# A change to a kernel

A Trainium2 kernel in raw Bass for eight cores. Each change is traced through the code before it is run; then its result is given, and at the end why.

## The inputs

From the reference program:

~~~python
kernel_name = 'mk_recurrent_d1_jaxref_2048_e7dc9e'
def setup_inputs(seed: int = 0):
    np.random.seed(seed)
    _w = jnp.asarray
    def _L0_attn_setup():
        import jax, jax.numpy as jnp
        import numpy as np
        import math
        DIM = 2048
        NUM_HEADS = 32
        HEAD_DIM = DIM // NUM_HEADS
        SEQ_LEN = 2048
        BATCH = 2
        ROPE_BASE = 10000.0
        def apply_rope(inputs, positions):
            head_dim = inputs.shape[-1]
            fraction = 2.0 * jnp.arange(head_dim // 2, dtype=inputs.dtype) / head_dim
            timescale = ROPE_BASE ** fraction
            sinusoid = positions[:, None] / timescale[None, None, :]
            sinusoid = sinusoid[..., None]
            sin = jnp.sin(sinusoid)
            cos = jnp.cos(sinusoid)
            first, second = jnp.split(inputs, 2, axis=-1)
            return jnp.concatenate([first * cos - second * sin, second * cos + first * sin], axis=-1)
        key = jax.random.key(seed)
        ks = jax.random.split(key, 9)
        s = 0.02
        inp = {'x': jax.random.normal(ks[0], (BATCH, SEQ_LEN, DIM), dtype=jnp.float32), 'wq_w': jax.random.normal(ks[1], (DIM, DIM), dtype=jnp.float32) * s, 'wq_b': jnp.zeros((DIM,), dtype=jnp.float32), 'wk_w': jax.random.normal(ks[2], (DIM, DIM), dtype=jnp.float32) * s, 'wk_b': jnp.zeros((DIM,), dtype=jnp.float32), 'wv_w': jax.random.normal(ks[3], (DIM, DIM), dtype=jnp.float32) * s, 'wv_b': jnp.zeros((DIM,), dtype=jnp.float32), 'wo_w': jax.random.normal(ks[4], (DIM, DIM), dtype=jnp.float32) * s, 'wo_b': jnp.zeros((DIM,), dtype=jnp.float32)}
        return inp
    _L0_attn_in = _L0_attn_setup()
    def _L0_ffn_setup():
        import jax, jax.numpy as jnp
        import numpy as np
        EPS = 1e-08
        def _quantize(w):
            gamma = jnp.mean(jnp.abs(w))
            return jnp.clip(jnp.round(w / (gamma + EPS)), -1.0, 1.0)
        def _bitlinear(x, w):
            return jnp.matmul(x, _quantize(w).T)
        key = jax.random.key(seed)
        k1, k2, k3, k4 = jax.random.split(key, 4)
        d, h = (2048, 5632)
        x = jax.random.normal(k1, (4, 2048, d), dtype=jnp.float32)
        w1 = jax.random.normal(k2, (h, d), dtype=jnp.float32)
        w2 = jax.random.normal(k3, (h, d), dtype=jnp.float32)
        w3 = jax.random.normal(k4, (d, h), dtype=jnp.float32)
        return {'x': x, 'w1': w1, 'w2': w2, 'w3': w3}
    _L0_ffn_in = _L0_ffn_setup()
    _d = {
        "L0_attn_x": _L0_attn_in["x"],
        "L0_attn_wq_w": _L0_attn_in["wq_w"],
        "L0_attn_wq_b": _L0_attn_in["wq_b"],
        "L0_attn_wk_w": _L0_attn_in["wk_w"],
        "L0_attn_wk_b": _L0_attn_in["wk_b"],
        "L0_attn_wv_w": _L0_attn_in["wv_w"],
        "L0_attn_wv_b": _L0_attn_in["wv_b"],
        "L0_attn_wo_w": _L0_attn_in["wo_w"],
        "L0_attn_wo_b": _L0_attn_in["wo_b"],
        "L0_ffn_w1": _L0_ffn_in["w1"],
        "L0_ffn_w2": _L0_ffn_in["w2"],
        "L0_ffn_w3": _L0_ffn_in["w3"],
    }
    _x0 = _d["L0_attn_x"]
    _d["L0_attn_x"] = jax.random.normal(jax.random.fold_in(jax.random.key(seed), 1), (8, 2048, 2048), dtype=_x0.dtype)
    del _x0
    return _d
~~~

## The kernel

This version passes the check below. Parts that the changes do not touch are left out, as marked.

~~~python
import contextlib
import math
import numpy as np
import ml_dtypes
import concourse.bass as bass
import concourse.mybir as mybir
from concourse.bass_utils import run_bass_kernel_spmd
F32 = mybir.dt.float32
BF16 = mybir.dt.bfloat16
AF = mybir.ActivationFunctionType
ALU = mybir.AluOpType
AX = mybir.AxisListType
class Cfg:
    def __init__(self, L=2048, NH=32, H=5632):
        self.L = L
        self.NH = NH
        self.HD = 64
        self.D = NH * self.HD
        self.H = H
        self.LT = L // 128
        self.DT = self.D // 128
        self.HT = H // 128
        self.OC = self.D // 512
        self.QB = L // 512
def build_nc(cfg: Cfg):
    L, D, H, NH = cfg.L, cfg.D, cfg.H, cfg.NH
    LT, DT, HT, OC, QB = cfg.LT, cfg.DT, cfg.HT, cfg.OC, cfg.QB
    NPR = NH // 2
    NSG = NPR // 4
    HH = HT // 2
    nc = bass.Bass("TRN2", target_bir_lowering=False, detect_race_conditions=False)
    es = contextlib.ExitStack()
    x_in = nc.dram_tensor("x", [L, D], F32, kind="ExternalInput")
    wqk = nc.dram_tensor("wqk", [NPR * 128, DT * 256], F32, kind="ExternalInput")
    wv = nc.dram_tensor("wv", [OC * 128, DT * 512], F32, kind="ExternalInput")
    wo = nc.dram_tensor("wo", [OC * 128, DT * 512], F32, kind="ExternalInput")
    w1 = nc.dram_tensor("w1", [H, D], F32, kind="ExternalInput")
    w2 = nc.dram_tensor("w2", [H, D], F32, kind="ExternalInput")
    w3 = nc.dram_tensor("w3", [H, D], F32, kind="ExternalInput")
    bqk_c = nc.dram_tensor("bqk", [128, 2 * NPR], F32, kind="ExternalInput")
    bv_c = nc.dram_tensor("bv", [1, D], F32, kind="ExternalInput")
    bo_c = nc.dram_tensor("bo", [1, D], F32, kind="ExternalInput")
    tab_c = nc.dram_tensor("tab_c", [NPR * 128, 2 * L], BF16, kind="ExternalInput")
    cst_c = nc.dram_tensor("cst_c", [128, 320], BF16, kind="ExternalInput")
    sel_c = nc.dram_tensor("sel_c", [128, 2], F32, kind="ExternalInput")
    out_t = nc.dram_tensor("out", [L, D], F32, kind="ExternalOutput")
    ctx_sc = nc.dram_tensor("ctx_sc", [D, L], BF16, kind="Internal")
    s_sc = nc.dram_tensor("s_sc", [L, D], BF16, kind="Internal")
    hid_sc = nc.dram_tensor("hid_sc", [LT * 128, HT * 128], BF16, kind="Internal")
    def SEM(n):
        return es.enter_context(nc.semaphore(n))
    TOP = nc.sbuf_top
    X_SZ = DT * L * 2
    V_SZ = 4 * LT * 192 * 2
    O_XNT = (TOP - (X_SZ + 2 * V_SZ + 94208)) // 64 * 64
    O_V0 = O_XNT + X_SZ
    O_V1 = O_V0 + V_SZ
    O_WQK = O_V1 + V_SZ
    O_WV = O_WQK + 16384
    O_QK = O_WV + 16384
    O_ROPE = O_QK + 16384
    O_TAB = O_ROPE + 12288
    O_EXP = O_TAB + 8192
    O_CS = O_EXP + 6144
    O_R = O_CS + 4096
    O_CTX = O_R + 2048
    O_GAM = O_CTX + 4096
    assert O_GAM + 8192 <= TOP
    nc.sbuf_top = O_XNT
    def SB(n, sh, dt):
        return es.enter_context(nc.sbuf_tensor(n, sh, dt))
    def AT(n, sh, dt, off):
        return nc.alloc_sbuf_tensor_at(n, sh, dt, offset=off)
# ... lines 74 to 76 left out
    bvb = SB("bvb", [128, 512], BF16)
# ... lines 78 to 80 left out
    nm, nx, lnx, selx, mex = small[:, 12:16], small[:, 16:18], small[:, 18:19], small[:, 20:22], small[:, 22:24]
    negm = [small[:, 24:26], small[:, 26:28]]
# ... lines 83 to 86 left out
    XNT = AT("XNT", [128, DT * L], BF16, O_XNT)
    V = [AT("V0", [128, 4 * LT * 192], BF16, O_V0), AT("V1", [128, 4 * LT * 192], BF16, O_V1)]
# ... lines 89 to 91 left out
    Wqk = [AT(f"Wqk{i}", [128, DT * 256], BF16, O_WQK + 8192 * i) for i in range(2)]
    Wv = AT("Wv", [128, DT * 512], BF16, O_WV)
    qT = [AT(f"qT{i}", [128, L], BF16, O_QK + 8192 * i) for i in range(2)]
    kT = [AT(f"kT{i}", [128, L], BF16, O_QK + 8192 * i + 4096) for i in range(2)]
    qe = [AT(f"qe{i}", [128, 1024], BF16, O_ROPE + 2048 * i) for i in range(2)]
    qs = [AT(f"qs{i}", [128, 1024], BF16, O_ROPE + 4096 + 2048 * i) for i in range(2)]
    sq = [AT(f"sq{i}", [128, 1024], BF16, O_ROPE + 8192 + 2048 * i) for i in range(2)]
    tab = AT("tab", [128, 2 * L], BF16, O_TAB)
    expb = [AT(f"expb{i}", [128, 1024], BF16, O_EXP + 2048 * i) for i in range(3)]
    cs = AT("cs", [128, 1024], F32, O_CS)
    rr = AT("rr", [128, 512], F32, O_R)
    ctxo = [AT(f"ctxo{i}", [128, 512], BF16, O_CTX + 1024 * i) for i in range(QB)]
    gch = [AT(f"gch{i}", [128, 1024], F32, O_GAM + 4096 * i) for i in range(2)]
    wos = [AT("wo0", [128, DT * 512], BF16, O_WV), AT("wo1", [128, DT * 512], BF16, O_V0)]
# ... lines 106 to 127 left out
    with contextlib.ExitStack() as ps_a:
        sc = [ps_a.enter_context(nc.psum_tensor(f"sc{i}", [128, 1024], F32)) for i in range(2)]
        psc = ps_a.enter_context(nc.psum_tensor("psc", [128, 1024], F32))
        R = [ps_a.enter_context(nc.psum_tensor(f"ring{i}", [128, 512], F32)) for i in range(2)]
    with contextlib.ExitStack() as ps_b:
        pstr = [ps_b.enter_context(nc.psum_tensor(f"pstr{i}", [128, 1024], BF16)) for i in range(4)]
    with contextlib.ExitStack() as ps_c:
        px1 = [ps_c.enter_context(nc.psum_tensor(f"px1_{i}", [128, 512], F32)) for i in range(4)]
        px2 = [ps_c.enter_context(nc.psum_tensor(f"px2_{i}", [128, 512], F32)) for i in range(4)]
    with contextlib.ExitStack() as ps_d:
        po = [ps_d.enter_context(nc.psum_tensor(f"po{i}", [128, 1024], F32)) for i in range(4)]
    d_cst, d_sel, d_bqk = SEM("d_cst"), SEM("d_sel"), SEM("d_bqk")
    d_x = [SEM(f"d_x{i}") for i in range(3)]
    d_tab = SEM("d_tab")
    d_wqk = [SEM("d_wqk0"), SEM("d_wqk1")]
    d_wv, d_bv = SEM("d_wv"), SEM("d_bv")
    d_sw = [SEM("d_swap0"), SEM("d_swap1")]
    d_g = [SEM("d_gamma0"), SEM("d_gamma1")]
    d_ctx = [SEM(f"d_ctx_st{i}") for i in range(QB)]
    d_wo = [SEM("d_wo0"), SEM("d_wo1")]
# ... lines 148 to 160 left out
    p_it = SEM("p_item")
    a_qk, v_ro, g_sq = SEM("a_qk_evicted"), SEM("v_rope"), SEM("g_square")
    v_v, v_nr, v_nx, a_ln, v_sel = SEM("v_v"), SEM("v_norm"), SEM("v_normmax"), SEM("a_lognorm"), SEM("v_sel")
    a_m, v_neg = SEM("a_bound"), SEM("v_bound")
    p_sc, a_ex, v_mk, p_av = SEM("p_scores"), SEM("a_exp"), SEM("v_masked"), SEM("p_context")
    v_cs, a_r, v_cx = SEM("v_ctx_copied"), SEM("a_reciprocal"), SEM("v_ctx")
# ... lines 167 to 172 left out
    STEPS = [(p, qb, kt) for p in range(NPR) for qb in range(QB) for kt in range(4 * qb + 4)]
    NT = len(STEPS)
    SPP = NT // NPR
    NB = NPR * QB
    MK = [0]
    for (p, qb, kt) in STEPS:
        MK.append(MK[-1] + (1 if kt >= 4 * qb else 0))
    BLK_END = {t: p * QB + qb for t, (p, qb, kt) in enumerate(STEPS) if kt == 4 * qb + 3}
    NMM = {"q": DT, "k": DT, "v": DT, "o": DT, "n": 2, "m": 1, "g": 1}
    ITEMS, BANK, PREV = [], [], []
    user = [-1, -1]
    longs = [0]
    def new_item(kind, a, b):
        if NMM[kind] == DT:
            bank = longs[0] % 2
            longs[0] += 1
        else:
            bank = longs[0] % 2
        ITEMS.append((kind, a, b))
        BANK.append(bank)
        PREV.append(user[bank])
        user[bank] = len(ITEMS) - 1
        return len(ITEMS) - 1
    STARTUP = []
    def startup_item(kind, a, b):
        STARTUP.append((kind, a, b, new_item(kind, a, b)))
# ... lines 199 to 213 left out
    startup_item("n", 0, 3)
    startup_item("m", 0, 0)
    CHUNK = [[] for _ in range(NT)]
    ENDS = [[] for _ in range(NT + 8)]
    def place(item, m, t):
        if CHUNK[t] and CHUNK[t][-1][0] == item:
            CHUNK[t][-1] = (item, CHUNK[t][-1][1], m + 1)
        else:
            CHUNK[t].append((item, m, m + 1))
        if m + 1 == NMM[ITEMS[item][0]]:
            ENDS[t].append(item)
    def fill(base, seq, inside, steps):
        tot = DT * len(seq) + sum(NMM[i[0]] for i in inside.values())
        k = 0
        for s in seq:
            item = new_item(*s)
            for m in range(DT):
                place(item, m, base + k * steps // tot)
                k += 1
                if (s, m) in inside:
                    short = new_item(*inside[(s, m)])
                    for mm in range(NMM[inside[(s, m)][0]]):
                        place(short, mm, base + k * steps // tot)
                    k += NMM[inside[(s, m)][0]]
    for p in range(NPR - 1):
        P = p + 1
# ... lines 240 to 246 left out
            fill(p * SPP, qk + [("v", g, vt + j) for j in range(4)], inside, SPP)
        else:
            fill(p * SPP, qk, inside, 27)
            for b, t in ((2, 33), (3, 34)):
                short = new_item("n", P, b)
                place(short, 0, p * SPP + t)
                place(short, 1, p * SPP + t)
# ... lines 254 to 256 left out
    O_IN = 10
# ... lines 258 to 262 left out
    NIT = len(ITEMS)
    IDX = {s: i for i, s in enumerate(ITEMS)}
    ended = [s[3] for s in STARTUP if s[0] != "t"] + [i for ends in ENDS for i in ends] + list(range(
        IDX[("o", 0, O_IN)] if O_IN < LT else IDX[("o", 1, 0)], NIT))
    FIN = {item: i + 1 for i, item in enumerate(ended)}
    assert len(ended) == NIT and len(FIN) == NIT
    QKH = {}
    ORD = {}
# ... lines 271 to 276 left out
        if kind in "qk":
            QKH[4 * a + 2 * (b // 2) + (kind == "k")] = cnt[c]
    ROPE_AT = [[] for _ in range(NT)]
    for p in range(1, NPR):
        for h, s in enumerate((("q", p, 1), ("k", p, 1), ("q", p, 3), ("k", p, 3))):
            t = next(t for t in range(NT) if IDX[s] in ENDS[t])
            ROPE_AT[t + 4].append(4 * p + h)
    SEL_AT = [-1] * NT
    for p in range(1, NPR):
        SEL_AT[(p - 1) * SPP + 37] = p
    NG1 = 2 * HT
    NG = 2 * NG1
    GSTEPS = (NPR - 1) * SPP
    def g_upto(t):
        return min(t, GSTEPS) * NG // GSTEPS
    NW = 2 * HT
    NU = HT * 4
    NP = HT * 4
    NN = 2 * LT
    NK = 2 * NN
    U3 = 4 * (HH + 1)
    def p3_upto(u):
        return max(0, u - U3) * 2 * HT // (NU - U3)
    def gamma_src(j):
        jj = j % NG1
        return (w1, w2)[j // NG1].ap()[(jj // 2) * 128:(jj // 2) * 128 + 128, (jj % 2) * 1024:(jj % 2) * 1024 + 1024]
    def w3_piece(j):
        half, ht, q = j // (2 * HT), (j // 2) % HT, j % 2
        return ht, half * 1024 + q * 512, (w3a, w3b)[half][ht][:, q * 512:(q + 1) * 512]
    def out_slice(n, t):
        return t.ap()[(n % LT) * 128:(n % LT) * 128 + 128, (n // LT) * 1024:(n // LT) * 1024 + 1024]
    def sp_program(e):
        def swap(h):
            s = h % 2
            e.wait_ge(a_qk, QKH[h])
            if h >= 2:
                e.wait_ge(v_ro, 3 * (h - 1))
            for q in range(4):
                e.dma_start(out=qs[s][q * 32:q * 32 + 32, :],
                            in_=qe[s][(q ^ 1) * 32:(q ^ 1) * 32 + 32, :]).then_inc(d_sw[s], 16)
        def tab_load(p):
            if p >= 1:
                e.wait_ge(v_ro, 12 * p)
            e.dma_start(out=tab[:, :], in_=tab_c.ap()[p * 128:(p + 1) * 128, :]).then_inc(d_tab, 16)
        def gamma_load(j):
            if j >= 2:
                e.wait_ge(v_gr, j - 1)
            e.dma_start(out=gch[j % 2][:, :], in_=gamma_src(j)).then_inc(d_g[j % 2], 16)
        def ctx_store(b):
            p, qb = b // QB, b % QB
            e.wait_ge(v_cx, 2 * (b + 1))
            e.dma_start(out=ctx_sc.ap()[p * 128:(p + 1) * 128, qb * 512:(qb + 1) * 512],
                        in_=ctxo[qb][:, :]).then_inc(d_ctx[qb], 16)
        def piece_load(i):
            for qb in range(QB):
                e.wait_ge(d_ctx[qb], 16 * (i + 1))
            e.dma_start(out=piece[i][:, :], in_=ctx_sc.ap()[i * 128:(i + 1) * 128, :]).then_inc(d_pc, 16)
        def s_store(u):
            oc, lt = u // LT, u % LT
            e.wait_ge(v_o, u + 1)
            e.dma_start(out=s_sc.ap()[lt * 128:(lt + 1) * 128, oc * 512:(oc + 1) * 512],
                        in_=stile[u % 4][:, :]).then_inc(d_st[u % 4], 16)
        def w12_load(i):
            if i >= 3:
                e.wait_ge(v_q, 2 * (i - 2))
            e.dma_start(out=stg[i % 3][:, :],
                        in_=(w1, w2)[i % 2].ap()[(i // 2) * 128:(i // 2) * 128 + 128, :]).then_inc(d_stg[i % 3], 16)
        def g3_load(j):
            if j >= 2:
                e.wait_ge(v_g3, j - 1)
            e.dma_start(out=g3[j % 2][:, :], in_=w3.ap()[j * 128:(j + 1) * 128, :]).then_inc(d_g3[j % 2], 16)
        def w3_load(j):
            ht, c0, _ = w3_piece(j)
            if j >= 2:
                e.wait_ge(v_q3, 2 * (j - 1))
            e.dma_start(out=w3s[j % 2][:, :],
                        in_=w3.ap()[ht * 128:(ht + 1) * 128, c0:c0 + 512]).then_inc(d_w3s[j % 2], 16)
        def hid_load(k):
            lt, half = (k // 2) % LT, k % 2
            e.wait_ge(d_hst[lt // 4], 16 * (HH if k == 0 else HT))
            if k < 3:
                e.wait_ge(v_q, 2 * NW)
            else:
                e.wait_ge(p_hc, k - 2)
            e.dma_start(out=hch[k % 3][:, :],
                        in_=hid_sc.ap()[lt * 128:(lt + 1) * 128,
                                        half * HH * 128:(half + 1) * HH * 128]).then_inc(d_hch[k % 3], 16)
        e.dma_start(out=cst[:, :], in_=cst_c.ap()).then_inc(d_cst, 16)
        e.dma_start(out=bqk[:, :], in_=bqk_c.ap()).then_inc(d_bqk, 16)
        e.dma_start(out=sel[:, :], in_=sel_c.ap()).then_inc(d_sel, 16)
        for lt in range(LT):
            if lt >= 3:
                e.wait_ge(v_xc, lt - 2)
            e.dma_start(out=xs[lt % 3][:, :], in_=x_in.ap()[lt * 128:(lt + 1) * 128, :]).then_inc(d_x[lt % 3], 16)
            if lt == 2:
                tab_load(0)
            if lt == 11:
                swap(0)
# ... lines 375 to 377 left out
        tab_load(1)
        gamma_load(0)
        gamma_load(1)
        for t in range(NT + 4):
            if t < NT:
                for item in ENDS[t - 2] if t >= 2 else []:
                    kind, a, b = ITEMS[item]
# ... lines 385 to 389 left out
                for j in range(g_upto(t) + 2, g_upto(t + 1) + 2):
                    if j < NG:
                        gamma_load(j)
                if t == (NPR - 2) * SPP + 36:
                    e.wait_ge(p_av, 2 * SPP * 12)
                    e.wait_ge(p_it, FIN[IDX[("n", NPR - 1, 3)]])
                    e.wait_ge(v_ro, 12 * NPR)
                    for i in range(11):
                        piece_load(i)
                if t == (NPR - 1) * SPP + 2:
                    e.wait_ge(p_av, 2 * SPP * (NPR - 1))
                    w12_load(0)
                    e.wait_ge(v_gr, NG)
                    piece_load(11)
                    piece_load(12)
                    e.wait_ge(p_sc, 2 * SPP * (NPR - 1))
                    piece_load(13)
                if t == (NPR - 1) * SPP + 4:
                    piece_load(14)
            for item in ENDS[t - 1] if t >= 1 else []:
                kind, a, b = ITEMS[item]
                if kind == "o":
                    s_store(a * LT + b)
            if t - 4 in BLK_END and STEPS[t - 4][0] < NPR - 1:
                ctx_store(BLK_END[t - 4])
        e.wait_ge(p_av, 2 * NT)
        w12_load(1)
        for u in range(O_IN, OC * LT):
            s_store(u)
        e.wait_ge(p_it, NIT)
        for i in range(4):
            e.wait_ge(d_st[i], 16 * (OC * LT // 4))
# ... lines 422 to 442 left out
    def act_program(e):
        def evict_qk(item):
            kind, p, lb = ITEMS[item]
            h = 4 * p + 2 * (lb // 2) + (kind == "k")
            c = 2 * p + (kind == "k")
            e.wait_ge(p_it, FIN[item])
            if h >= 2:
                e.wait_ge(v_ro, 3 * (h - 1))
            e.activation(qe[h % 2][:, (lb % 2) * 512:(lb % 2) * 512 + 512], R[BANK[item]][:, :], AF.Identity,
                         bias=bqk[:, c:c + 1]).then_inc(a_qk, 1)
        def log_norm(p):
            e.wait_ge(v_nx, 2 * (p + 1))
            if p >= 1:
                e.wait_ge(v_sel, p)
            e.activation(lnx[:, :], nx[:, 1:2], AF.Ln).then_inc(a_ln, 1)
        def bound(item):
            p = ITEMS[item][1]
            e.wait_ge(p_it, FIN[item])
            if p >= 1:
                e.wait_ge(v_neg, p)
            e.activation(mex[:, :], R[BANK[item]][:, 0:2], AF.Exp).then_inc(a_m, 1)
        def reciprocal(b):
            e.wait_ge(v_cs, b + 1)
            if b >= 1:
                e.wait_ge(v_cx, 2 * b)
            e.activation(rr[0:64, :], cs[64:128, 0:512], AF.Ln, scale=2.0 ** 52).then_inc(a_r, 1)
            e.activation(rr[64:128, :], cs[0:64, 512:1024], AF.Ln, scale=2.0 ** 52).then_inc(a_r, 1)
            e.wait_ge(a_r, 3 * b + 2)
            e.activation(rr[:, :], rr[:, :], AF.Exp, bias=rsc[:, :], scale=-1.0).then_inc(a_r, 1)
        e.preload_act_table_set("sqrt_and_others")
        e.wait_ge(v_ms, 3)
# ... lines 474 to 517 left out
        def hid_store(u):
            ht, lb = u // 4, u % 4
            e.wait_ge(v_hd, u + 1)
            e.dma_start(out=bass.AP(hid_sc, lb * 4 * 128 * HT * 128 + ht * 128,
                                    [[HT * 128, 128], [128 * HT * 128, 4], [1, 128]]),
                        in_=hidb[lb][:, :].rearrange("p (a c) -> p a c", a=4)).then_inc(d_hst[lb], 16)
# ... lines 524 to 533 left out
        def out_load(n):
            e.dma_start(out=xob[:, :], in_=out_slice(n, x_in)).then_inc(d_xob, 16)
            e.dma_start(out=sob[:, :], in_=out_slice(n, s_sc)).then_inc(d_sob, 16)
# ... lines 537 to 556 left out
    def pe_program(e):
        def bank_free(item):
            if PREV[item] >= 0:
                kind = ITEMS[PREV[item]][0]
                sem = {"q": a_qk, "k": a_qk, "v": v_v, "n": v_nr, "m": a_m, "g": v_th, "o": v_o}[kind]
                e.wait_ge(sem, ORD[PREV[item]])
        def run_item(item, m0, m1):
            kind, a, b = ITEMS[item]
            ps = R[BANK[item]]
            if m0 == 0:
                bank_free(item)
                if kind in "qk":
                    if kind == "q" and b == 0:
                        e.wait_ge(d_wqk[a % 2], 16 * (a // 2 + 1))
                    if a == 0:
                        e.wait_ge(a_xnt, 8 * (b + 1))
                elif kind == "v":
                    if b == 0:
                        e.wait_ge(d_wv, 16 * (a + 1))
                    if a == 0:
                        e.wait_ge(a_xnt, 2 * (b + 1))
                elif kind == "n":
                    e.wait_ge(g_sq, 4 * a + 2 * (b // 2) + 2)
                elif kind == "m":
                    e.wait_ge(v_sel, a + 1)
                elif kind == "g":
                    e.wait_ge(v_gs, 2)
                elif kind == "o":
                    if b == 0:
                        e.wait_ge(d_wo[a % 2], 16 * (a // 2 + 1))
                    if a == 0 and b == 0:
                        e.wait_ge(d_pc, 16 * (NPR - 1))
            for m in range(m0, m1):
                first, last = m == 0, m == NMM[kind] - 1
# ... lines 591 to 629 left out
        def scores(t):
            p, qb, kt = STEPS[t]
            off = max(0, kt - 4 * qb) * 128
            if t % SPP == 0:
                e.wait_ge(v_ro, 12 * (p + 1))
                if p == 0:
                    e.wait_ge(a_xnt, 2 * LT)
# ... lines 637 to 643 left out
        def context(t):
# ... lines 645 to 647 left out
            if t % (4 * SPP) == 0:
                e.wait_ge(v_v, LT * (g + 1))
                e.wait_ge(g_ms, 2)
            if kt == 0:
                e.wait_ge(v_cs, p * QB + qb)
            e.wait_ge(a_ex, 2 * (t + 1))
            if kt >= 4 * qb:
                e.wait_ge(v_mk, MK[t + 1])
            for h in range(2):
                c = pl * LT * 192 + kt * 192 + h * 64
                e.matmul(psc[:, h * 512 + off:h * 512 + 512], V[g % 2][:, c:c + 128],
                         expb[t % 3][:, h * 512:h * 512 + 512 - off],
                         start=(kt == 0), stop=(kt == 4 * qb + 3)).then_inc(p_av, 1)
        scores(0)
        scores(1)
# ... lines 663 to 670 left out
        for u in range(NU):
            ht, lb = u // 4, u % 4
            if u == 0:
                e.wait_ge(v_cs, NB)
            if u == 2:
                e.wait_ge(v_o, OC * LT)
            if u == U3 - 4:
# ... lines 678 to 724 left out
    def dve_program(e):
        def stats(lt):
            b = lt % 2
            e.wait_ge(d_x[lt % 3], 16 * (lt // 3 + 1))
            if lt >= 2:
                e.wait_ge(a_sd, lt - 1)
                e.wait_ge(v_xc, lt - 1)
            for j in range(4):
                e.bn_stats(st6[b][:, 6 * j:6 * j + 6], xs[lt % 3][:, j * 512:(j + 1) * 512]).then_inc(v_st, 1)
            e.wait_ge(v_st, 5 * lt + 4)
            e.bn_aggr(mv[b][:, :], st6[b][:, :]).then_inc(v_st, 1)
        def centre(lt):
            b = lt % 2
            e.wait_ge(a_sd, lt + 1)
            e.reciprocal(rstd[b][:, :], std[b][:, :]).then_inc(v_rs, 1)
            e.wait_ge(v_rs, lt + 1)
            if lt >= 2:
                e.wait_ge(p_tr, 2 * (lt - 1))
            e.tensor_scalar(xc[b][:, :], xs[lt % 3][:, :], mv[b][:, 0:1], rstd[b][:, 0:1],
                            ALU.subtract, ALU.mult).then_inc(v_xc, 1)
        def evict_v(item):
            g, lt = ITEMS[item][1], ITEMS[item][2]
            e.wait_ge(p_it, FIN[item])
            if lt == 0:
                e.wait_ge(d_bv, 16 * (g + 1))
                if g == 1:
                    e.wait_ge(p_tr, 2 * LT)
                elif g >= 2:
                    e.wait_ge(p_av, 2 * 4 * SPP * (g - 1))
            e.tensor_tensor(bass.AP(V[g % 2], lt * 192, [[4 * LT * 192, 128], [LT * 192, 4], [128, 2], [1, 64]]),
                            bass.AP(R[BANK[item]], 0, [[512, 128], [128, 4], [64, 2], [1, 64]]),
                            bass.AP(bvb, 0, [[512, 128], [128, 4], [64, 2], [1, 64]]), ALU.add).then_inc(v_v, 1)
        def norm(item):
            p, lb = ITEMS[item][1], ITEMS[item][2]
            e.wait_ge(p_it, FIN[item])
            if p >= 1:
                e.wait_ge(v_nx, 2 * p)
            e.tensor_reduce(nm[:, lb:lb + 1], R[BANK[item]][:, :], AX.X, ALU.max).then_inc(v_nr, 1)
            if lb == 3:
                e.wait_ge(v_nr, 4 * (p + 1))
                e.tensor_reduce(nx[:, 0:1], nm[:, :], AX.X, ALU.max).then_inc(v_nx, 1)
                e.wait_ge(v_nx, 2 * p + 1)
                if p >= 1:
                    e.wait_ge(a_ln, p)
                e.tensor_scalar_max(nx[:, 1:2], nx[:, 0:1], 1e-30).then_inc(v_nx, 1)
        def select(p):
            e.wait_ge(a_ln, p + 1)
            if p >= 1:
                e.wait_ge(p_it, FIN[IDX[("m", p - 1, 0)]])
            else:
                e.wait_ge(d_sel, 16)
            e.tensor_scalar_mul(selx[:, :], sel[:, :], lnx[:, 0:1]).then_inc(v_sel, 1)
        def bound(p):
            e.wait_ge(a_m, p + 1)
            if p >= 2:
                e.wait_ge(a_ex, 2 * SPP * (p - 1))
            e.tensor_scalar_mul(negm[p % 2][:, :], mex[:, :], -0.125).then_inc(v_neg, 1)
        def rope(h):
            p, s = h // 4, h % 2
            c0 = ((h % 4) // 2) * 1024
            dst = (qT, kT)[s][p % 2]
            e.wait_ge(d_sw[s], 64 * (h // 2 + 1))
            e.wait_ge(a_qk, QKH[h])
            if h % 4 == 0:
                e.wait_ge(d_tab, 16 * (p + 1))
                if p >= 2:
                    e.wait_ge(p_sc, 2 * SPP * (p - 1))
                elif p == 1:
                    e.wait_ge(v_xc, LT)
            e.tensor_tensor(qe[s][:, :], qe[s][:, :], tab[:, c0:c0 + 1024], ALU.mult).then_inc(v_ro, 1)
            e.tensor_tensor(qs[s][:, :], qs[s][:, :], tab[:, L + c0:L + c0 + 1024], ALU.mult).then_inc(v_ro, 1)
            e.wait_ge(v_ro, 3 * h + 2)
            if h >= 8:
                e.wait_ge(g_sq, h - 7)
            e.tensor_tensor(dst[:, c0:c0 + 1024], qe[s][:, :], qs[s][:, :], ALU.add).then_inc(v_ro, 1)
        def o_evict(item):
            oc, lt = ITEMS[item][1], ITEMS[item][2]
            u = oc * LT + lt
            e.wait_ge(p_it, FIN[item])
            if u == 0:
                e.wait_ge(d_bo, 16)
                e.wait_ge(p_av, 2 * SPP * (NPR - 2))
            if u >= 4:
                e.wait_ge(d_st[u % 4], 16 * (u // 4))
            e.tensor_tensor(stile[u % 4][:, :], R[BANK[item]][:, :], bob[:, oc * 512:(oc + 1) * 512],
                            ALU.add).then_inc(v_o, 1)
        def w12_quant(i):
            k = i % 2
            e.wait_ge(d_stg[i % 3], 16 * (i // 3 + 1))
            if i >= 4:
                e.wait_ge((p_f1, p_f2)[k], 4 * (i // 2 - 1))
            e.tensor_scalar(wb[i % 4][:, :], stg[i % 3][:, :], nthv[:, k:k + 1], 1.0,
                            ALU.is_ge, ALU.subtract).then_inc(v_q, 1)
            e.wait_ge(v_q, 2 * i + 1)
            e.scalar_tensor_tensor(wb[i % 4][:, :], stg[i % 3][:, :], thv[:, k:k + 1], wb[i % 4][:, :],
                                   ALU.is_gt, ALU.add).then_inc(v_q, 1)
        def w3_quant(j):
            dst = w3_piece(j)[2]
            if j < 2 * HT:
                e.wait_ge(d_w3s[j % 2], 16 * (j // 2 + 1))
            else:
                e.wait_ge(d_w3p[j % 2], 16 * (j // 2 - HT + 1))
            e.tensor_scalar(dst, w3s[j % 2][:, :], nthv[:, 2:3], 1.0,
                            ALU.is_ge, ALU.subtract).then_inc(v_q3, 1)
            e.wait_ge(v_q3, 2 * j + 1)
            e.scalar_tensor_tensor(dst, w3s[j % 2][:, :], thv[:, 2:3], dst,
                                   ALU.is_gt, ALU.add).then_inc(v_q3, 1)
# ... lines 832 to 834 left out
        for lt in range(LT + 1):
# ... lines 836 to 855 left out
        norm(IDX[("n", 0, 3)])
        select(0)
        bound(0)
        for t in range(NT + 5):
            if t < NT and STEPS[t][2] >= 4 * STEPS[t][1]:
                e.wait_ge(a_ex, 2 * (t + 1))
                ex = bass.AP(expb[t % 3], 0, [[1024, 128], [512, 2], [1, 128]])
                e.tensor_tensor(ex, ex, bass.AP(cst, 0, [[320, 128], [0, 2], [1, 128]]), ALU.mult).then_inc(v_mk, 1)
            for item in ENDS[t - 1] if t >= 1 else []:
                kind = ITEMS[item][0]
# ... lines 866 to 871 left out
                elif kind == "g":
                    e.wait_ge(p_it, FIN[item])
                    e.tensor_scalar(thv[:, 0:2], R[BANK[item]][:, 0:2], 0.5 / (H * D), 0.5e-8,
                                    ALU.mult, ALU.add).then_inc(v_th, 1)
                    e.wait_ge(v_th, 1)
                    e.tensor_scalar_mul(nthv[:, 0:2], thv[:, 0:2], -1.0).then_inc(v_th, 1)
            if t - 1 in BLK_END:
                b = BLK_END[t - 1]
                e.wait_ge(p_av, 2 * t)
                if b >= 1:
                    e.wait_ge(v_cx, 2 * b)
                    e.wait_ge(a_r, 3 * b)
                e.tensor_copy(cs[:, :], psc[:, :]).then_inc(v_cs, 1)
            if t < NT:
                if SEL_AT[t] >= 0:
                    select(SEL_AT[t])
                if t >= 2 and SEL_AT[t - 2] >= 0:
                    bound(SEL_AT[t - 2])
                for h in ROPE_AT[t]:
                    rope(h)
            if t - 4 in BLK_END:
                b = BLK_END[t - 4]
                qb = b % QB
                e.wait_ge(a_r, 3 * (b + 1))
                if b >= QB:
                    e.wait_ge(d_ctx[qb], 16 * (b // QB))
                e.tensor_tensor(ctxo[qb][0:64, :], cs[0:64, 0:512], rr[0:64, :], ALU.mult).then_inc(v_cx, 1)
                e.tensor_tensor(ctxo[qb][64:128, :], cs[64:128, 512:1024], rr[64:128, :],
                                ALU.mult).then_inc(v_cx, 1)
            for j in range(g_upto(t), g_upto(t + 1)):
                e.wait_ge(d_g[j % 2], 16 * (j // 2 + 1))
                e.tensor_reduce(gacc[:, j:j + 1], gch[j % 2][:, :], AX.X, ALU.add,
# ... lines 904 to 909 left out
        for u in range(O_IN, OC * LT):
            o_evict(IDX[("o", u // LT, u % LT)])
            if u == 24:
                e.wait_ge(p_sc, 2 * NT)
                w12_quant(0)
            if u == 40:
                w12_quant(1)
        e.wait_ge(p_it, NIT)
        for u in range(NU):
            ht, lb = u // 4, u % 4
# ... lines 920 to 946 left out
        for n in range(NN):
# ... lines 948 to 950 left out
            for c in range(1 if n < NN - 1 else 2):
                cc = slice(0, 1024) if n < NN - 1 else slice(c * 512, (c + 1) * 512)
                e.wait_ge(a_g, n + c + 1)
                e.wait_ge(d_sob, 16 * (n + 1))
                e.tensor_tensor(po[n % 4][:, cc], po[n % 4][:, cc], sob[:, cc], ALU.mult).then_inc(v_sg, 1)
                e.wait_ge(d_xob, 16 * (n + 1))
                e.wait_ge(v_sg, n + c + 1)
                e.tensor_tensor(xob[:, cc], po[n % 4][:, cc], xob[:, cc], ALU.add).then_inc(v_ou, 1)
    def pool_program(e):
        def wqk_load(p):
            if p >= 2:
                e.wait_ge(p_it, FIN[IDX[("k", p - 2, 3)]])
            e.dma_start(out=Wqk[p % 2][:, :], in_=wqk.ap()[p * 128:(p + 1) * 128, :]).then_inc(d_wqk[p % 2], 16)
        def wv_load(g):
            if g >= 1:
                e.wait_ge(p_it, FIN[IDX[("v", g - 1, LT - 1)]])
                e.wait_ge(v_v, LT * g)
            e.dma_start(out=Wv[:, :], in_=wv.ap()[g * 128:(g + 1) * 128, :]).then_inc(d_wv, 16)
            e.dma_start(out=bvb[:, :], in_=bass.AP(bv_c, g * 512, [[0, 128], [1, 512]])).then_inc(d_bv, 16)
        def square(h):
            p, s = h // 4, h % 2
            c0 = ((h % 4) // 2) * 1024
            src = (qT, kT)[s][p % 2][:, c0:c0 + 1024]
            e.wait_ge(v_ro, 3 * (h + 1))
            if h >= 2:
                e.wait_ge(p_it, FIN[IDX[("n", p, 1) if h % 4 >= 2 else ("n", p - 1, 3)]])
            e.tensor_tensor(sq[s][:, :], src, src, ALU.mult).then_inc(g_sq, 1)
        def wo_load(oc):
            e.dma_start(out=wos[oc % 2][:, :], in_=wo.ap()[oc * 128:(oc + 1) * 128, :]).then_inc(d_wo[oc % 2], 16)
        wqk_load(0)
        wv_load(0)
        e.memset(bass.AP(V[0], 64, [[4 * LT * 192, 128], [192, 4 * LT], [1, 64]]), 1.0).then_inc(g_ms, 1)
        square(0)
        square(1)
        wqk_load(1)
        square(2)
        square(3)
        e.wait_ge(p_tr, 2 * LT)
        e.memset(bass.AP(V[1], 64, [[4 * LT * 192, 128], [192, 4 * LT], [1, 64]]), 1.0).then_inc(g_ms, 1)
        for t in range(NT):
            p, i = t // SPP, t % SPP
            if i == 1 and p % 4 == 0 and p // 4 + 1 < NSG:
                wv_load(p // 4 + 1)
            for h in ROPE_AT[t]:
                square(h)
            if i == 34 and p + 3 < NPR:
                wqk_load(p + 3)
            if i == 34 and p == 0:
                wqk_load(2)
            if t == 12 * SPP + 4:
                e.wait_ge(p_av, 2 * 12 * SPP)
                e.wait_ge(p_it, FIN[IDX[("v", NSG - 1, LT - 1)]])
                wo_load(0)
                wo_load(1)
            if t == 13 * SPP + 4:
                e.wait_ge(p_av, 2 * 13 * SPP)
                e.dma_start(out=bob[:, :], in_=bass.AP(bo_c, 0, [[0, 128], [1, D]])).then_inc(d_bo, 16)
        for oc in range(2, OC):
            e.wait_ge(p_it, FIN[IDX[("o", oc - 2, LT - 1)]])
            wo_load(oc)
        e.wait_ge(v_hd, NU)
        for b in range(4):
            e.wait_ge(d_hst[b], 16 * HT)
        for j in range(2 * HT, NP):
            ht, c0, _ = w3_piece(j)
            e.wait_ge(v_q3, 2 * (j - 1))
            e.dma_start(out=w3s[j % 2][:, :],
                        in_=w3.ap()[ht * 128:(ht + 1) * 128, c0:c0 + 512]).then_inc(d_w3p[j % 2], 16)
    with nc.allow_low_precision(reason="bf16 transposes and bf16 staging by design"), \
         nc.Block() as block:
        @block.sync
        def _(e):
            sp_program(e)
        @block.scalar
        def _(e):
            act_program(e)
        @block.tensor
        def _(e):
            pe_program(e)
        @block.vector
        def _(e):
            dve_program(e)
        @block.gpsimd
        def _(e):
            pool_program(e)
    return nc
def make_consts(cfg: Cfg):
    L, NH = cfg.L, cfg.NH
# ... lines 1039 to 1052 left out
def column_blocks(cfg, w, n):
    w = np.asarray(w, np.float32)
    w = w.reshape(w.shape[0] // n, n, cfg.DT, 128)
    return w.transpose(0, 3, 2, 1)
def make_in_maps(cfg, x_all, wq_, bq_, wk_, bk_, wv_, bv_, wo_, bo_, w1_, w2_, w3_, n_cores):
    tab, cst, sel = make_consts(cfg)
    def flat(a):
        return np.ascontiguousarray(a, np.float32).reshape(a.shape[0] * 128, -1)
# ... lines 1061 to 1080 left out
def kernel(L0_attn_x, L0_attn_wq_w, L0_attn_wq_b, L0_attn_wk_w, L0_attn_wk_b,
           L0_attn_wv_w, L0_attn_wv_b, L0_attn_wo_w, L0_attn_wo_b,
           L0_ffn_w1, L0_ffn_w2, L0_ffn_w3):
    cfg = Cfg()
    nc = build_nc(cfg)
    in_maps = make_in_maps(cfg, L0_attn_x, L0_attn_wq_w, L0_attn_wq_b,
                           L0_attn_wk_w, L0_attn_wk_b, L0_attn_wv_w, L0_attn_wv_b,
                           L0_attn_wo_w, L0_attn_wo_b, L0_ffn_w1, L0_ffn_w2,
                           L0_ffn_w3, 8)
    res = run_bass_kernel_spmd(nc, in_maps, core_ids=list(range(8)))
    return np.stack([np.asarray(res.results[b]["out"], np.float32) for b in range(8)])
~~~

## The check

Each version is built for the chip and then run in the instruction-level simulator with its race detector on. The run must end, and the outputs must be finite and agree with the reference within bounds. A version can fail by a data race, a semaphore race, a deadlock, NaN or inf, wrong values, a read of memory that it has not written, or a refusal by the build. The simulator fills memory that was never written with NaN and refuses most reads of bytes that still belong to an earlier tile.

## Change 1, to the kernel above

~~~diff
--- before.py
+++ after.py
@@ -214,7 +214,7 @@
     startup_item("n", 0, 3)
     startup_item("m", 0, 0)
     CHUNK = [[] for _ in range(NT)]
-    ENDS = [[] for _ in range(NT + 8)]
+    ENDS = [[] for _ in range(NT + 9)]
     def place(item, m, t):
         if CHUNK[t] and CHUNK[t][-1][0] == item:
             CHUNK[t][-1] = (item, CHUNK[t][-1][1], m + 1)
@@ -247,7 +247,7 @@
             fill(p * SPP, qk + [("v", g, vt + j) for j in range(4)], inside, SPP)
         else:
             fill(p * SPP, qk, inside, 27)
-            for b, t in ((2, 33), (3, 34)):
+            for b, t in ((2, 32), (3, 33)):
                 short = new_item("n", P, b)
                 place(short, 0, p * SPP + t)
                 place(short, 1, p * SPP + t)
@@ -277,16 +277,18 @@
         if kind in "qk":
             QKH[4 * a + 2 * (b // 2) + (kind == "k")] = cnt[c]
     ROPE_AT = [[] for _ in range(NT)]
+    SQ_AT = [[] for _ in range(NT)]
     for p in range(1, NPR):
         for h, s in enumerate((("q", p, 1), ("k", p, 1), ("q", p, 3), ("k", p, 3))):
             t = next(t for t in range(NT) if IDX[s] in ENDS[t])
-            ROPE_AT[t + 4].append(4 * p + h)
+            ROPE_AT[t + 6].append(4 * p + h)
+            SQ_AT[t + 2].append(4 * p + h)
     SEL_AT = [-1] * NT
     for p in range(1, NPR):
         SEL_AT[(p - 1) * SPP + 37] = p
     NG1 = 2 * HT
     NG = 2 * NG1
-    GSTEPS = (NPR - 1) * SPP
+    GSTEPS = (NPR - 2) * SPP + 20
     def g_upto(t):
         return min(t, GSTEPS) * NG // GSTEPS
     NW = 2 * HT
@@ -368,7 +370,7 @@
             if lt >= 3:
                 e.wait_ge(v_xc, lt - 2)
             e.dma_start(out=xs[lt % 3][:, :], in_=x_in.ap()[lt * 128:(lt + 1) * 128, :]).then_inc(d_x[lt % 3], 16)
-            if lt == 2:
+            if lt == 8:
                 tab_load(0)
             if lt == 11:
                 swap(0)
@@ -378,7 +380,7 @@
         tab_load(1)
         gamma_load(0)
         gamma_load(1)
-        for t in range(NT + 4):
+        for t in range(NT + 6):
             if t < NT:
                 for item in ENDS[t - 2] if t >= 2 else []:
                     kind, a, b = ITEMS[item]
@@ -390,28 +392,37 @@
                 for j in range(g_upto(t) + 2, g_upto(t + 1) + 2):
                     if j < NG:
                         gamma_load(j)
-                if t == (NPR - 2) * SPP + 36:
+                if t == (NPR - 2) * SPP + 2:
                     e.wait_ge(p_av, 2 * SPP * 12)
-                    e.wait_ge(p_it, FIN[IDX[("n", NPR - 1, 3)]])
-                    e.wait_ge(v_ro, 12 * NPR)
-                    for i in range(11):
+                    e.wait_ge(p_it, FIN[IDX[("k", NPR - 2, 3)]])
+                    for i in range(4):
                         piece_load(i)
-                if t == (NPR - 1) * SPP + 2:
-                    e.wait_ge(p_av, 2 * SPP * (NPR - 1))
-                    w12_load(0)
+                if t == (NPR - 2) * SPP + 24:
                     e.wait_ge(v_gr, NG)
                     piece_load(11)
                     piece_load(12)
+                if t == (NPR - 2) * SPP + 31:
+                    e.wait_ge(p_it, FIN[IDX[("k", NPR - 1, 3)]])
+                    piece_load(4)
+                    piece_load(5)
+                if t == (NPR - 2) * SPP + 36:
+                    e.wait_ge(v_ro, 12 * NPR)
+                    e.wait_ge(p_it, FIN[IDX[("n", NPR - 1, 3)]])
+                    for i in range(6, 11):
+                        piece_load(i)
+                if t == (NPR - 1) * SPP + 2:
                     e.wait_ge(p_sc, 2 * SPP * (NPR - 1))
                     piece_load(13)
+                    e.wait_ge(p_av, 2 * SPP * (NPR - 1))
+                    w12_load(0)
                 if t == (NPR - 1) * SPP + 4:
                     piece_load(14)
             for item in ENDS[t - 1] if t >= 1 else []:
                 kind, a, b = ITEMS[item]
                 if kind == "o":
                     s_store(a * LT + b)
-            if t - 4 in BLK_END and STEPS[t - 4][0] < NPR - 1:
-                ctx_store(BLK_END[t - 4])
+            if t - 5 in BLK_END and STEPS[t - 5][0] < NPR - 1:
+                ctx_store(BLK_END[t - 5])
         e.wait_ge(p_av, 2 * NT)
         w12_load(1)
         for u in range(O_IN, OC * LT):
@@ -462,7 +473,7 @@
                 e.wait_ge(v_neg, p)
             e.activation(mex[:, :], R[BANK[item]][:, 0:2], AF.Exp).then_inc(a_m, 1)
         def reciprocal(b):
-            e.wait_ge(v_cs, b + 1)
+            e.wait_ge(v_cs, 2 * (b + 1))
             if b >= 1:
                 e.wait_ge(v_cx, 2 * b)
             e.activation(rr[0:64, :], cs[64:128, 0:512], AF.Ln, scale=2.0 ** 52).then_inc(a_r, 1)
@@ -567,12 +578,12 @@
                 bank_free(item)
                 if kind in "qk":
                     if kind == "q" and b == 0:
-                        e.wait_ge(d_wqk[a % 2], 16 * (a // 2 + 1))
+                        e.wait_ge(d_wqk[a % 2], 64 * (a // 2 + 1))
                     if a == 0:
                         e.wait_ge(a_xnt, 8 * (b + 1))
                 elif kind == "v":
                     if b == 0:
-                        e.wait_ge(d_wv, 16 * (a + 1))
+                        e.wait_ge(d_wv, 64 * (a + 1))
                     if a == 0:
                         e.wait_ge(a_xnt, 2 * (b + 1))
                 elif kind == "n":
@@ -583,7 +594,7 @@
                     e.wait_ge(v_gs, 2)
                 elif kind == "o":
                     if b == 0:
-                        e.wait_ge(d_wo[a % 2], 16 * (a // 2 + 1))
+                        e.wait_ge(d_wo[a % 2], 64 * (a // 2 + 1))
                     if a == 0 and b == 0:
                         e.wait_ge(d_pc, 16 * (NPR - 1))
             for m in range(m0, m1):
@@ -648,12 +659,12 @@
             if t % (4 * SPP) == 0:
                 e.wait_ge(v_v, LT * (g + 1))
                 e.wait_ge(g_ms, 2)
-            if kt == 0:
-                e.wait_ge(v_cs, p * QB + qb)
             e.wait_ge(a_ex, 2 * (t + 1))
             if kt >= 4 * qb:
                 e.wait_ge(v_mk, MK[t + 1])
             for h in range(2):
+                if kt == 0 and p + qb > 0:
+                    e.wait_ge(v_cs, 2 * (p * QB + qb) - 1 + h)
                 c = pl * LT * 192 + kt * 192 + h * 64
                 e.matmul(psc[:, h * 512 + off:h * 512 + 512], V[g % 2][:, c:c + 128],
                          expb[t % 3][:, h * 512:h * 512 + 512 - off],
@@ -671,7 +682,7 @@
         for u in range(NU):
             ht, lb = u // 4, u % 4
             if u == 0:
-                e.wait_ge(v_cs, NB)
+                e.wait_ge(v_cs, 2 * NB)
             if u == 2:
                 e.wait_ge(v_o, OC * LT)
             if u == U3 - 4:
@@ -778,7 +789,7 @@
             e.wait_ge(a_m, p + 1)
             if p >= 2:
                 e.wait_ge(a_ex, 2 * SPP * (p - 1))
-            e.tensor_scalar_mul(negm[p % 2][:, :], mex[:, :], -0.125).then_inc(v_neg, 1)
+            e.tensor_scalar_mul(negm[p % 2][:, :], mex[:, :], -0.125 * (1 + 2.0 ** -6)).then_inc(v_neg, 1)
         def rope(h):
             p, s = h // 4, h % 2
             c0 = ((h % 4) // 2) * 1024
@@ -791,12 +802,18 @@
                     e.wait_ge(p_sc, 2 * SPP * (p - 1))
                 elif p == 1:
                     e.wait_ge(v_xc, LT)
+            e.wait_ge(g_sq, h + 1)
             e.tensor_tensor(qe[s][:, :], qe[s][:, :], tab[:, c0:c0 + 1024], ALU.mult).then_inc(v_ro, 1)
             e.tensor_tensor(qs[s][:, :], qs[s][:, :], tab[:, L + c0:L + c0 + 1024], ALU.mult).then_inc(v_ro, 1)
             e.wait_ge(v_ro, 3 * h + 2)
-            if h >= 8:
-                e.wait_ge(g_sq, h - 7)
             e.tensor_tensor(dst[:, c0:c0 + 1024], qe[s][:, :], qs[s][:, :], ALU.add).then_inc(v_ro, 1)
+        def scale(b):
+            qb = b % QB
+            e.wait_ge(a_r, 3 * (b + 1))
+            if b >= QB:
+                e.wait_ge(d_ctx[qb], 16 * (b // QB))
+            e.tensor_tensor(ctxo[qb][0:64, :], cs[0:64, 0:512], rr[0:64, :], ALU.mult).then_inc(v_cx, 1)
+            e.tensor_tensor(ctxo[qb][64:128, :], cs[64:128, 512:1024], rr[64:128, :], ALU.mult).then_inc(v_cx, 1)
         def o_evict(item):
             oc, lt = ITEMS[item][1], ITEMS[item][2]
             u = oc * LT + lt
@@ -856,7 +873,7 @@
         norm(IDX[("n", 0, 3)])
         select(0)
         bound(0)
-        for t in range(NT + 5):
+        for t in range(NT + 6):
             if t < NT and STEPS[t][2] >= 4 * STEPS[t][1]:
                 e.wait_ge(a_ex, 2 * (t + 1))
                 ex = bass.AP(expb[t % 3], 0, [[1024, 128], [512, 2], [1, 128]])
@@ -875,13 +892,16 @@
                                     ALU.mult, ALU.add).then_inc(v_th, 1)
                     e.wait_ge(v_th, 1)
                     e.tensor_scalar_mul(nthv[:, 0:2], thv[:, 0:2], -1.0).then_inc(v_th, 1)
+            if t - 5 in BLK_END:
+                scale(BLK_END[t - 5])
             if t - 1 in BLK_END:
                 b = BLK_END[t - 1]
-                e.wait_ge(p_av, 2 * t)
                 if b >= 1:
                     e.wait_ge(v_cx, 2 * b)
                     e.wait_ge(a_r, 3 * b)
-                e.tensor_copy(cs[:, :], psc[:, :]).then_inc(v_cs, 1)
+                for h in range(2):
+                    e.wait_ge(p_av, 2 * (t - 1) + h + 1)
+                    e.tensor_copy(cs[:, h * 512:(h + 1) * 512], psc[:, h * 512:(h + 1) * 512]).then_inc(v_cs, 1)
             if t < NT:
                 if SEL_AT[t] >= 0:
                     select(SEL_AT[t])
@@ -889,15 +909,6 @@
                     bound(SEL_AT[t - 2])
                 for h in ROPE_AT[t]:
                     rope(h)
-            if t - 4 in BLK_END:
-                b = BLK_END[t - 4]
-                qb = b % QB
-                e.wait_ge(a_r, 3 * (b + 1))
-                if b >= QB:
-                    e.wait_ge(d_ctx[qb], 16 * (b // QB))
-                e.tensor_tensor(ctxo[qb][0:64, :], cs[0:64, 0:512], rr[0:64, :], ALU.mult).then_inc(v_cx, 1)
-                e.tensor_tensor(ctxo[qb][64:128, :], cs[64:128, 512:1024], rr[64:128, :],
-                                ALU.mult).then_inc(v_cx, 1)
             for j in range(g_upto(t), g_upto(t + 1)):
                 e.wait_ge(d_g[j % 2], 16 * (j // 2 + 1))
                 e.tensor_reduce(gacc[:, j:j + 1], gch[j % 2][:, :], AX.X, ALU.add,
@@ -957,57 +968,65 @@
                 e.wait_ge(v_sg, n + c + 1)
                 e.tensor_tensor(xob[:, cc], po[n % 4][:, cc], xob[:, cc], ALU.add).then_inc(v_ou, 1)
     def pool_program(e):
-        def wqk_load(p):
-            if p >= 2:
+        def wqk_load(p, j):
+            if p >= 2 and j == 0:
                 e.wait_ge(p_it, FIN[IDX[("k", p - 2, 3)]])
-            e.dma_start(out=Wqk[p % 2][:, :], in_=wqk.ap()[p * 128:(p + 1) * 128, :]).then_inc(d_wqk[p % 2], 16)
-        def wv_load(g):
-            if g >= 1:
+            e.dma_start(out=Wqk[p % 2][:, j * 1024:(j + 1) * 1024],
+                        in_=wqk.ap()[p * 128:(p + 1) * 128, j * 1024:(j + 1) * 1024]).then_inc(d_wqk[p % 2], 16)
+        def wv_load(g, j):
+            if g >= 1 and j == 0:
                 e.wait_ge(p_it, FIN[IDX[("v", g - 1, LT - 1)]])
                 e.wait_ge(v_v, LT * g)
-            e.dma_start(out=Wv[:, :], in_=wv.ap()[g * 128:(g + 1) * 128, :]).then_inc(d_wv, 16)
-            e.dma_start(out=bvb[:, :], in_=bass.AP(bv_c, g * 512, [[0, 128], [1, 512]])).then_inc(d_bv, 16)
+            e.dma_start(out=Wv[:, j * 2048:(j + 1) * 2048],
+                        in_=wv.ap()[g * 128:(g + 1) * 128, j * 2048:(j + 1) * 2048]).then_inc(d_wv, 16)
+            if j == 3:
+                e.dma_start(out=bvb[:, :], in_=bass.AP(bv_c, g * 512, [[0, 128], [1, 512]])).then_inc(d_bv, 16)
         def square(h):
             p, s = h // 4, h % 2
-            c0 = ((h % 4) // 2) * 1024
-            src = (qT, kT)[s][p % 2][:, c0:c0 + 1024]
-            e.wait_ge(v_ro, 3 * (h + 1))
+            e.wait_ge(a_qk, QKH[h])
             if h >= 2:
                 e.wait_ge(p_it, FIN[IDX[("n", p, 1) if h % 4 >= 2 else ("n", p - 1, 3)]])
-            e.tensor_tensor(sq[s][:, :], src, src, ALU.mult).then_inc(g_sq, 1)
-        def wo_load(oc):
-            e.dma_start(out=wos[oc % 2][:, :], in_=wo.ap()[oc * 128:(oc + 1) * 128, :]).then_inc(d_wo[oc % 2], 16)
-        wqk_load(0)
-        wv_load(0)
+            e.tensor_tensor(sq[s][:, :], qe[s][:, :], qe[s][:, :], ALU.mult).then_inc(g_sq, 1)
+        def wo_load(oc, j):
+            e.dma_start(out=wos[oc % 2][:, j * 2048:(j + 1) * 2048],
+                        in_=wo.ap()[oc * 128:(oc + 1) * 128, j * 2048:(j + 1) * 2048]).then_inc(d_wo[oc % 2], 16)
         e.memset(bass.AP(V[0], 64, [[4 * LT * 192, 128], [192, 4 * LT], [1, 64]]), 1.0).then_inc(g_ms, 1)
+        e.wait_ge(d_x[0], 16)
+        for j in range(4):
+            wqk_load(0, j)
+        e.wait_ge(d_x[2], 16)
+        for j in range(4):
+            wv_load(0, j)
         square(0)
         square(1)
-        wqk_load(1)
+        for j in range(4):
+            wqk_load(1, j)
         square(2)
         square(3)
         e.wait_ge(p_tr, 2 * LT)
         e.memset(bass.AP(V[1], 64, [[4 * LT * 192, 128], [192, 4 * LT], [1, 64]]), 1.0).then_inc(g_ms, 1)
         for t in range(NT):
             p, i = t // SPP, t % SPP
-            if i == 1 and p % 4 == 0 and p // 4 + 1 < NSG:
-                wv_load(p // 4 + 1)
-            for h in ROPE_AT[t]:
+            if i in (1, 4, 7, 10) and p % 4 == 0 and p // 4 + 1 < NSG:
+                wv_load(p // 4 + 1, i // 3)
+            if i in (12, 14, 16, 18) and p == 0:
+                wqk_load(2, i // 2 - 6)
+            for h in SQ_AT[t]:
                 square(h)
-            if i == 34 and p + 3 < NPR:
-                wqk_load(p + 3)
-            if i == 34 and p == 0:
-                wqk_load(2)
-            if t == 12 * SPP + 4:
+            if i in (28, 31, 34, 37) and p + 3 < NPR:
+                wqk_load(p + 3, (i - 28) // 3)
+            if t == 12 * SPP + 2:
                 e.wait_ge(p_av, 2 * 12 * SPP)
                 e.wait_ge(p_it, FIN[IDX[("v", NSG - 1, LT - 1)]])
-                wo_load(0)
-                wo_load(1)
+            if p == 12 and i in (2, 7, 12, 17, 22, 27, 32, 37):
+                wo_load(i // 20, (i // 5) % 4)
             if t == 13 * SPP + 4:
                 e.wait_ge(p_av, 2 * 13 * SPP)
                 e.dma_start(out=bob[:, :], in_=bass.AP(bo_c, 0, [[0, 128], [1, D]])).then_inc(d_bo, 16)
         for oc in range(2, OC):
             e.wait_ge(p_it, FIN[IDX[("o", oc - 2, LT - 1)]])
-            wo_load(oc)
+            for j in range(4):
+                wo_load(oc, j)
         e.wait_ge(v_hd, NU)
         for b in range(4):
             e.wait_ge(d_hst[b], 16 * HT)
~~~

### Trace

1. Hunks in order.
- `ENDS` gets NT + 9 entries.
- Items n(P,2) and n(P,3) move from steps 33, 34 to 32, 33.
- `ROPE_AT` goes from t+4 to t+6; new `SQ_AT` is t+2.
- `GSTEPS` shrinks to 14·40+20 = 580.
- `tab_load(0)` moves to lt == 8.
- The SP loop runs to NT + 6. Piece loads are regrouped, and `w12_load(0)` moves behind piece 13.
- `ctx_store` goes from t−4 to t−5.
- `v_cs` counts two per block (ACT, PE, DVE); `cs` and `psc` are copied by halves.
- `d_wqk`, `d_wv`, `d_wo` count 64 per weight block, four DMAs each.
- `negm` gets a factor 1+2^-6.
- `rope` waits on `g_sq` h+1; `square` reads `qe` instead of `qT`/`kT`.
- `scale(b)` is factored out and placed at t−5, ahead of the `cs` copy.
- Pool loads are cut in four and rescheduled.

2. Constants. QB = 4, so a pair has 4+8+12+16 = 40 steps: SPP = 40, NPR = 16, NT = 640. Block ends lie at i = 3, 11, 23, 39 in each pair. The last step of pair 14 is t = 599, with qb = 3 and kt = 15.

3. Split `psc` copy. For block b ≥ 1, PE waits `2 * (p * QB + qb) - 1 + h`. With b = 1 this is 1 for h = 0 and 2 for h = 1, exactly the first and second halves of block 0. DVE copies half h after `p_av` reaches `2 * (t - 1) + h + 1`, which is that half's last matmul. Does a copy meet a matmul in one bank? Each half is 512 fp32 values, 2 KiB, one bank. The halves are in different banks, and each pair of accesses within a bank has its own wait. Closed.

4. Reuse of `cs` and `rr`. Block ends at 39 and 43 are the closest, four apart. At DVE t = 44, `scale` (t−5 = 39) comes before the copy (t−1 = 43). The copy waits `v_cx` 2b and `a_r` 3b, so both are already obtainable. Had `scale` come after the copy, the copy would wait on itself; the new order avoids that. ACT `reciprocal(b)` waits 2(b+1), both halves. The `u == 0` wait becomes 2·NB, which matches.

5. `square` on `qe`. It waits `a_qk` at `QKH[h]`, the eviction of both halves of `qe[s]`. Can `rope` overwrite `qe[s]` first? `e.wait_ge(g_sq, h + 1)` stands before its first multiply. ACT's next eviction into that buffer waits `v_ro` 3(h−1), completion of rope(h−2), which is behind square(h−2). The old g_sq h−7 guard protected `dst` from Pool reads, and Pool no longer reads `dst`. Rotation keeps the norm apart from bf16 rounding, and the enlarged bound allows for that. The values stay finite by this argument.

6. Does the new rope-to-square dependence make a cycle? square(4p+2) needs n(p,1), a PE item in the fill. The exact `inside` positions are in left-out lines 240 to 246, and the startup order on DVE is in 836 to 855. The printed lines cannot fully close this, and no finding rests on it. For the last group, k(P,3) ends within 27 steps, its square is listed about step 28, n(P,2) is at 32 and rope follows about 32. The order is consistent.

7. Split weight loads. `wqk_load(p, j)` covers 4·1024 = 4096 = DT·256 columns; the `Wv` and `wos` pieces cover 4·2048 = 8192. The indices (i−28)//3, i//2−6 and i//3 each give 0..3. For `wo`, i = 2,7,12,17 gives oc 0, j 0..3, and 22,27,32,37 gives oc 1, j 0..3. Four DMAs share one semaphore, and the Trainium skill's DMA page warns that intermediate values do not say what landed. The consumers wait only for the full 64·(a//2+1), or 64·(a+1) for `d_wv`. The next group's j = 0 load waits for the previous user's PE item, which itself waited the full count. Closed. These casts are issued from Pool, the engine that may cast.

8. Gamma. `g_upto` reaches NG = 176 at t = 580. DVE performs the last reduce by step 579, and SP waits `v_gr` 176 at t = 584. `piece_load(11)` and (12) need pairs 11 and 12; pair 12 ended at step 519 and was stored at SP t = 524. No cycle.

9. Earlier piece groups on SP. At t = 562 pieces 0..3 need pairs 0..3, stored long before. At 591 pieces 4 and 5 follow k(15,3), placed by step 586. At 596 pieces 6..10 follow `v_ro` 192, with ropes by about 593. At 602 piece 13 needs pair 13: its end 559 was stored at t = 564. The piece addresses are in left-out lines 106 to 127, so the memory overlaps there cannot be judged. The count side is satisfiable.

10. Piece 14 at t = (NPR−1)·SPP+4 = 604. `piece_load(14)` runs `for qb in range(QB): e.wait_ge(d_ctx[qb], 16 * (i + 1))`, so it needs `d_ctx[3]` at 240, fifteen stores of qb = 3 (pairs 0..14). Which SP iteration issues the fifteenth? Pair 14 ends at 599, and `if t - 5 in BLK_END and STEPS[t - 5][0] < NPR - 1` holds for it at t = 604. That is the same iteration.

11. Order inside iteration 604. The `if t < NT:` body holds `if t == (NPR - 1) * SPP + 4: piece_load(14)`. The `ENDS[t - 1]` loop follows it, and only then comes `ctx_store(BLK_END[t - 5])`. So SP waits for `d_ctx[3]` ≥ 240 before it issues the DMA that would lift it. The pair 0..13 stores give 14·16 = 224. Before the change, t−4 = 599 put that store in iteration 603, one ahead of the load.

12. Can another instruction supply the 16? The only printed increment of `d_ctx` is in `ctx_store`, and its pair-14, qb-3 call comes after the wait on the same sequencer. For qb = 0, 1, 2 the pair-14 ends 563, 571, 583 were stored at 568, 576, 588, so those waits pass; qb = 3 alone blocks. The left-out `sp_program` lines 385 to 389 sit ahead of this point, and an extra store there would not fit the passing counts.

13. Consequence. SP stops at 604. `d_pc` stays at most at 14·16 = 224, while PE's o(0,0) waits `16 * (NPR - 1)` = 240. PE then stops in pair 15, and the rest waits behind it.

14. Weighing. The halved copies, the `qe` squares and the split loads hold on the printed lines. The startup order and the piece addresses stay open only where lines are missing. The SP self-wait at t = 604 depends on no schedule: the wait precedes its own producer in one instruction stream. The forecast is a deadlock.

Verdict before the run: it deadlocks (chance of passing: 3 in 100).

### Result

The version deadlocked.

~~~text
DeadlockException: Deadlock detected!
simulate(): machine quiescent with 5 timeline(s) still parked — deadlock:
  Core 0: SP waits for an instruction of its own.
  Core 0: SP is stuck at I-1206 (EventSemaphore, just before kernel.py:335): d_ctx_st3 (Sem118) is 224 and must be >= 240. SP I-1209 (DMACopy, kernel.py:330) would add 16, but comes 3 instructions after this wait, on the same engine.
  Core 0: PL is stuck at I-31538 (EventSemaphore, just before kernel.py:991): p_item (Sem154) is 273 and must be >= 289. PE I-15890 (Matmult, kernel.py:623) would add 1, but comes 38 instructions after I-15852, where PE is stuck; 63 more instructions would add to it.
  Core 0: ACT is stuck at I-6599 (EventSemaphore, just before kernel.py:517): p_scores (Sem165) is 1222 and must be >= 1223. PE I-15863 (Matmult, kernel.py:651) would add 1, but comes 11 instructions after I-15852, where PE is stuck; 57 more instructions would add to it.
  Core 0: DVE is stuck at I-28846 (EventSemaphore, just before kernel.py:880): a_exp (Sem166) is 1222 and must be >= 1224. ACT I-6601 (Activation, kernel.py:517) would add 1, but comes 2 instructions after I-6599, where ACT is stuck; 57 more instructions would add to it.
  Core 0: PE is stuck at I-15852 (EventSemaphore, just before kernel.py:623): d_pieces (Sem122) is 224 and must be >= 240. SP I-1207 (DMACopy, kernel.py:335) would add 16, but comes 1 instruction after I-1206, where SP is stuck.
~~~

## Trying a fix

Steps 10 and 11 found it: `d_ctx[3]` stands at 224 of 240, and the store that would add 16 comes three instructions later on SP. `piece_load(14)` must follow that store. Moving the load to iteration 605 keeps the new t−5 pairing of `scale` and `ctx_store`.

~~~diff
--- before.py
+++ after.py
@@ -416,5 +416,5 @@
                     e.wait_ge(p_av, 2 * SPP * (NPR - 1))
                     w12_load(0)
-                if t == (NPR - 1) * SPP + 4:
+                if t == (NPR - 1) * SPP + 5:
                     piece_load(14)
             for item in ENDS[t - 1] if t >= 1 else []:
~~~

Iteration 604 now issues the fifteenth qb = 3 store before `piece_load(14)` waits for it. That store needs DVE's scale(59) at t = 604, and DVE already got past that point in the failed run, so no new cycle is seen. `d_pc` can then reach 240 and release PE. Counts and buffers are unchanged. The risk is a fault hidden behind step 604, in the output projection, the FFN or the numeric comparison, partly in left-out lines. Chance of passing: 88 in 100.

The patched version passed the check.

The run confirms that the moved load ends the self-wait and that nothing behind step 604 fails the check; the patched version was not run on a chip. The patch cures the fault: the store is now issued before the wait for it. It gives up one SP loop iteration of lead for piece 14 and keeps the rest of the change. Placing that load after `ctx_store` within iteration 604 would remove the self-wait as well (not run).

## Why change 1 failed

A wait must not precede, in one instruction stream, an increment that its count cannot be reached without. The rule comes from the code and the message. Before the change `t - 4` put the store in iteration 603, one ahead of the load, and only that offset protected the load, which stands earlier in the loop body than the store. A chip would hang too (not run); the Trainium skill's page on hangs lists unsatisfiable semaphore waits as a usual cause.

The trace in hindsight. The forecast was right, and steps 10 and 11 decided it. Step 13 predicted PE's wait for 240, which the message shows. Step 12 partly inferred what left-out `sp_program` lines could hold; the message names only the late store as producer, which settles that. Step 6 left the startup order and the `inside` positions open. That core 0's engines get as far as pair 15, and that the patched version passes, settles that these make no deadlock. The pass also clears the piece addresses of step 9 for the simulator.

To carry over. When a store and a load that waits for it are issued by one sequencer from a step loop and either offset changes, compute the iteration of the last store each load needs. It must not be later than the load's, and where they coincide compare their order inside the loop body.
